# A change to a kernel

A Trainium2 kernel in raw Bass. Each change is traced through the code before it is run; then its result is given, and at the end why.

## The inputs

From the reference program:

~~~python
kernel_name = 'mk_conv_preact_d2_conv_nchw1024_r4_456f6f'
~~~

The reference program's inputs, by name, type and shape:

~~~text
x: float32 [16, 256, 32, 32]
L0_conv_W1: float32 [8, 16, 256]
L0_conv_b1: float32 [8, 16]
L0_conv_W2: float32 [8, 256, 16]
L0_conv_b2: float32 [8, 256]
L0_conv_Wg: float32 [8, 256]
L0_conv_bg: float32 [8]
L1_conv_in_proj_w: float32 [768, 256]
L1_conv_in_proj_b: float32 [768]
L1_conv_dw_w: float32 [256, 1, 3]
L1_conv_dw_b: float32 [256]
L1_conv_dbc_w: float32 [34, 256]
L1_conv_dbc_b: float32 [34]
L1_conv_A_log: float32 [2, 8]
L1_conv_Dparam: float32 [2]
L1_conv_mobius: float32 [2, 4]
L1_conv_out_proj_w: float32 [256, 256]
L1_conv_out_proj_b: float32 [256]
~~~

## The kernel

This version passes the check below. Parts that the changes do not touch are left out, as marked.

~~~python
import numpy as np
from contextlib import ExitStack
import concourse.bass as bass
from concourse import mybir
F32 = mybir.dt.float32
U32 = mybir.dt.uint32
ALU = mybir.AluOpType
ACT = mybir.ActivationFunctionType
AX = mybir.AxisListType
P = 128
B, C, IMG = 16, 256, 32
N = IMG * IMG
CT = C // P
H, S = 2, 8
E, R = 8, 16
NB = 2
PH = B // NB
NT = N // P
L = 16
CPT = P // L
NC = N // L
K1 = 1 + 2 * S
ROW = NB * (P + K1)
Q = NB * NT
HALF = 512
EPS = 1e-5
SEG, CUM, TOT = 0, Q * L, Q * L + Q
EEW = TOT + Q * CPT
# ... lines 29 to 36 left out
PRM_P, PRM_A, PRM_B, PRM_BIAS, PRM_W = 0, 2, 4, 6, 12
# ... lines 38 to 42 left out
    part = dict(
        ident=r == c, after=same & (r > c), upto=same & (r <= c), ones=np.ones((P, P)),
        group=((r // 8) == (c // 8)) / 8.0, before=c < r, notbefore=c >= r,
        fromstart=(r % L) <= c[:, :L], chunk=(r // L) == c[:, :CPT], causal=same & (c >= r),
        diag=(r % L) == c[:, :L],
        gridcol=np.concatenate([gx.reshape(NT, P).T, gy.reshape(NT, P).T], 1))
    table = np.concatenate([part[k].astype(np.float32) for k in CONST_WIDTHS], 1)
    return np.ascontiguousarray(table)
def build(nc, x_d, w1g_d, b1g_d, w2_d, b2_d, inw_d, inb_d, dww_d, dwb_d, dbcw_d, dbcb_d, alog_d,
          dpar_d, mob_d, outw_d, outb_d, const_d, out_d):
    with ExitStack() as ctx:
        def sb(name, width, dt=F32):
            return ctx.enter_context(nc.sbuf_tensor(name, [P, width], dt))
        def sem(name):
            return ctx.enter_context(nc.semaphore(name))
        def v(tensor, off, *dims, parts=P, p0=0):
            width = tensor.shape[1]
            assert off + sum(st_ * (n_ - 1) for st_, n_ in dims) < width if isinstance(off, int) else True, (tensor.name, off, dims)
            return bass.AP(tensor, p0 * width + off, [[width, parts]] + [list(d) for d in dims])
        xt_d = nc.dram_tensor("xt_scratch", [H * N, ROW], F32)
        yt_d = nc.dram_tensor("yt_scratch", [H * N, NB * P], F32)
        cd_d = nc.dram_tensor("cd_scratch", [H * N, S * NB], F32)
        cst = sb("cst", CONST_W)
        inw = sb("inw", CT * 3 * C)
        outw = sb("outw", CT * C)
        dbcw = sb("dbcw", CT * H * K1)
        small = sb("small", 96)
        xb = [sb("xb0", NB * CT * N), sb("xb1", NB * CT * N)]
        wsc = sb("wsc", NB * CT * 2 * C)
        xs = sb("xs", CT * (N + 2))
        xf = sb("xf", CT * N)
        stage = sb("stage", NT * H * ROW)
        xp = sb("xp", H * NT * ROW)
        crow = sb("crow", H * NT * L * S * NB)
        big = sb("big", S * EEW + S * Q * L)
# ... lines 78 to 86 left out
        ch = sb("ch", 4 * 2 * P)
        gt = sb("gt", NB * CT * N)
        rs = sb("rs", NB * CT * N)
        prm = sb("prm", B * PRM_W)
        pcur = sb("pcur", 2 * NB * PRM_W)
        idx = sb("idx", H * NT, U32)
        W_OFF = S * EEW
        INB, DWW, DWB, OUTB, DBCB, ANEG, DPAR, MOB = 0, 6, 12, 14, 16, 50, 66, 68
        pj = [ctx.enter_context(nc.psum_tensor(f"pj{i}", [P, HALF], F32)) for i in range(4)]
        tp = [ctx.enter_context(nc.psum_tensor(f"tp{i}", [P, HALF], F32)) for i in range(2)]
        sg = ctx.enter_context(nc.psum_tensor("sg", [P, HALF], F32))
        st = ctx.enter_context(nc.psum_tensor("st", [P, HALF], F32))
        def const(name, *dims, off=0, parts=P):
            width = CONST_WIDTHS[name]
            return v(cst, CONST_AT[name] + off, *(dims or ((1, width),)), parts=parts)
        weights_in = sem("weights_in")
        x_in = [[sem(f"x_in{par}{b}") for b in range(NB)] for par in range(2)]
        out_stored = [[sem(f"out_stored{par}{b}") for b in range(NB)] for par in range(2)]
# ... lines 105 to 111 stand in the diff
        stats_done_a = sem("stats_done_a")
        setup_v = sem("setup_v")
        setup_a = sem("setup_a")
        setup_p = sem("setup_p")
        setup_g = sem("setup_g")
# ... lines 117 to 130 stand in the diff
        sp_a = sem("sp_a")
        r_ready = sem("r_ready")
        sg_full = sem("sg_full")
# ... lines 134 to 137 left out
        m_step = sem("m_step")
        mblk_ready = sem("mblk_ready")
        st_full = sem("st_full")
# ... lines 141 to 154 stand in the diff
            eng.wait_ge(semaphore, value)
        def first(i):
            return isinstance(i, int) and i == 0
        def last_phase(i):
            return isinstance(i, int) and i == PH - 1
# ... lines 160 to 165 left out
        def x_view(par, b, ct, off=0, n=N):
            return v(xb[par], (b * CT + ct) * N + off, (1, n))
        x_dram = x_d.rearrange("b (t p) n -> p b t n", p=P)
        out_dram = out_d.rearrange("b (t p) n -> p b t n", p=P)
        block = ctx.enter_context(nc.Block())
        @block.sync
        def _(sp):
            def bcast(src, n):
                return bass.AP(src.tensor, 0, [[0, P], [1, n]])
            def load_x(i, par, b):
                at = i * NB + b
# ... lines 177 to 195 left out
            sp.dma_start(v(xp, 272, (1, 136), parts=1), b1g_d).then_inc(weights_in, 16)
            sp.dma_start(v(xp, 408, (1, C)), w2_d).then_inc(weights_in, 16)
            sp.dma_start(v(xp, 664, (1, C), parts=E), b2_d).then_inc(weights_in, 16)
            for i in range(2, PH + 2):
                sp.wait_ge(stats_done, i - 1)
                sp.wait_ge(stats_done_a, i - 1)
                for b in range(NB):
                    load_x(i % PH, i % 2, b)
            def load_rows(i):
                sp.wait_ge(rows_scattered, 256 * (i + 1))
                if first(i):
                    sp.wait_ge(params_ready, 1)
                else:
# ... lines 209 to 222 stand in the diff
                    sp.dma_start(bass.AP(yt_d, h * N * NB * P, [[NB * P, P], [P * NB * P, NT], [1, NB * P]]),
# ... lines 224 to 239 stand in the diff
                cycle(t * 2 + 2, 0, t + 1, True)
            for i in range(PH - 3, PH):
                cycle(i, i % 2, i // 2, i < PH - 2)
            for par in range(2):
                for b in range(NB):
                    sp.wait_ge(out_stored[par][b], 16 * (PH // 2))
        @block.gpsimd
        def _(pool):
            pool.wait_ge(params_ready, 1)
            def hold(semaphore, value):
                if isinstance(value, int) and value <= 0:
# ... lines 251 to 275 stand in the diff
                        k = h * NT + nt
# ... lines 277 to 294 stand in the diff
                        last = nc.gpsimd.tensor_tensor(
                            v(big, W_OFF + (s * Q + b * NT) * L, (L, NT), (1, L)),
# ... lines 297 to 323 stand in the diff
            def did(ins):
                ins.then_inc(setup_a, 1)
            act.wait_ge(weights_in, 16 * 16)
            did(nc.scalar.activation(v(small, ANEG, (1, 16)), v(small, ANEG, (1, 16)), ACT.Exp))
            act.wait_ge(setup_v, V_MOB)
            did(nc.scalar.activation(v(small, MOB + 10, (1, 2)), v(small, MOB + 8, (1, 2)), ACT.Sqrt))
            act.wait_ge(setup_g, 1)
            for k in range(4):
                last = nc.scalar.copy(v(crow, k * HALF, (1, HALF)), pj[k][:, :])
            did(last)
            for i in range(PH):
                act.wait_ge(x_in[i % 2][1], 16 * (i // 2 + 1))
# ... lines 336 to 339 left out
                nc.scalar.activation(v(gt, N, (1, N)), src, ACT.Square, accum_out=v(rs, 408 + i, (1, 1))).then_inc(stats_done_a, 1)
# ... lines 341 to 343 left out
            did(nc.scalar.activation(v(bc8, 0, (1, E), parts=B), v(bc8, 0, (1, E), parts=B), ACT.Exp,
                                     bias=v(bc8, 140, (1, 1), parts=B), accum_out=v(bc8, 141, (1, 1), parts=B)))
            act.wait_ge(setup_p, P_EXPERT)
            did(nc.scalar.activation(v(dts, 96, (1, 32)), v(tp[1], 0, (1, 32)), ACT.Exp, scale=-1.0))
            act.wait_ge(setup_v, V_VAR2)
            did(nc.scalar.activation(v(dts, 0, (1, 32)), v(dts, 0, (1, 32)), ACT.Sqrt))
# ... lines 350 to 365 stand in the diff
                    nc.scalar.activation(v(xf, ot * N, (1, N)), v(xf, ot * N, (1, N)), ACT.Silu,
                                         bias=v(small, DWB + ot, (1, 1))).then_inc(xf_ready, 1)
            def softplus(i):
# ... lines 369 to 372 left out
            def decays(i, h):
                act.wait_ge(sg_full, i * H + h + 1)
                if h == 0:
                    wait(act, y_full, i * Y_U)
                else:
                    act.wait_ge(w_ready, i * H + h)
                    act.wait_ge(hs_ready, (i * H + h) * NB * S)
                for s in range(S):
# ... lines 381 to 417 stand in the diff
                        act.wait_ge(o_full, i * O_U + k + 1)
                        nc.scalar.activation(v(rs, (b * CT + ot) * N + nt * HALF, (1, HALF)), pj[k % 4][:, :], ACT.Silu,
                                             bias=v(small, OUTB + ot, (1, 1))).then_inc(o_drained, 1)
# ... lines 421 to 444 stand in the diff
            n = [0]
            def link(ins):
                n[0] += 1
# ... lines 448 to 510 left out
                nc.vector.scalar_tensor_tensor(v(mblk, 2 * (N - P), (1, P)), span(lo, hi), mine, const("before"), ALU.is_le, ALU.mult, accum_out=count(2))
# ... lines 512 to 527 left out
            U = CT * B
            MEAN, SQ, T = 1024, 1024 + U, 1024 + 2 * U
# ... lines 530 to 598 left out
            nc.vector.tensor_copy(per_image(PRM_B), v(dts, 192, (B, CT), (1, B)))
            dve.wait_ge(setup_p, 6)
            link(nc.vector.tensor_tensor(v(prm, PRM_BIAS, (1, 6), (PRM_W, B)), v(tp[1], 0, (B, 6), (1, B)),
                                         v(small, INB, (1, 6), (0, B)), ALU.add))
            nc.vector.memset(v(m16, 0, (1, 1)), 0.0).then_inc(params_ready, 1)
# ... lines 604 to 610 stand in the diff
            def convolve(i, b):
                for ot in range(CT):
                    step = (i * NB + b) * CT * 3 + ot * 3
                    dve.wait_ge(a_drained, i * A_U + b * 4 + ot * 2 + 2)
                    wait(dve, x_full, (i * NB + b) * NT)
                    dst = v(xf, ot * N, (1, N))
                    tap = lambda k: v(xs, ot * (N + 2) + k, (1, N))
                    wt = lambda k: v(small, DWW + ot * 3 + k, (1, 1))
                    nc.vector.tensor_scalar(dst, tap(0), wt(0), None, ALU.mult).then_inc(conv_step, 1)
# ... lines 620 to 635 stand in the diff
            def part(h, off):
                return h * NT * ROW + NB * P + off
            def softplus(i):
# ... lines 639 to 641 left out
                wait(dve, sg_full, i * H)
                for h in range(H):
                    raw = v(xp, part(h, 0), (1, NB), (ROW, NT))
                    last = nc.vector.scalar_tensor_tensor(v(dts, AXO + h * Q, (NT, NB), (1, NT)), raw, -1.0, raw, ALU.mult, ALU.max)
                last.then_inc(sp_v, 1)
# ... lines 647 to 703 left out
            def token_weights(i, h):
# ... lines 705 to 707 left out
                nc.vector.tensor_tensor(W, W, v(bc8, DB, (1, S), (S, Q), (0, L)), ALU.mult).then_inc(m_step, 1)
                dve.wait_ge(m_step, ih * 3 + 1)
                nc.vector.tensor_reduce(m16[:, :], v(big, W_OFF, (1, Q * L), (Q * L, S)), AX.X, ALU.add).then_inc(m_step, 1)
                dve.wait_ge(m_step, ih * 3 + 2)
                nc.vector.scalar_tensor_tensor(v(m16, 0, (L, Q), (1, L)), const("diag", (0, Q), (1, L)),
                                               v(small, DPAR + h, (1, 1)), v(m16, 0, (L, Q), (1, L)),
                                               ALU.mult, ALU.add).then_inc(m_step, 1)
                dve.wait_ge(m_step, ih * 3 + 3)
# ... lines 716 to 740 stand in the diff
                    dve.wait_ge(o_drained, i * O_U + b * 4 + ot * 2 + 2)
                    nc.vector.tensor_tensor(x_view(par, b, ot), x_view(par, b, ot), v(rs, (b * CT + ot) * N, (1, N)),
                                            ALU.add).then_inc(out_ready, 1)
            def cycle(i, par, half):
                more = not last_phase(i)
# ... lines 746 to 777 stand in the diff
            U = CT * B
            MEAN, T = 1024, 1024 + 2 * U
            pe.wait_ge(weights_in, 16 * 16)
            pe.wait_ge(setup_v, V_DIAG)
            for k in range(4):
                last = nc.tensor.matmul(pj[k][:, :], const("ones"), v(big, k * HALF, (1, HALF)), start=True, stop=True)
            last.then_inc(setup_g, 1)
            pe.wait_ge(setup_v, V_STATS)
            nc.tensor.matmul(v(tp[0], 0, (1, 2 * U)), const("group"), v(rs, MEAN, (1, 2 * U)), start=True, stop=True).then_inc(setup_p, 1)
# ... lines 787 to 804 left out
            for ot in range(6):
                for ct in range(CT):
                    last = nc.tensor.matmul(v(tp[1], ot * B, (1, B)), v(inw, ct * 3 * C + ot * P, (1, P)),
# ... lines 808 to 810 left out
            def pj_slot(k, own, own_base, before):
                if k < 4:
                    if before:
                        wait(pe, before[0], before[1] - 3 + k)
                else:
                    pe.wait_ge(own, own_base + k - 3)
                return pj[k % 4]
            def tp_slot(k, own, own_base, before):
                if k < 2:
                    if before:
                        wait(pe, before[0], before[1] - 1 + k)
# ... lines 822 to 836 stand in the diff
                    o = tp_slot(nt, x_drained, i * X_U + b * NT, before)
                    tile = lambda ct: v(xf, ct * N + nt * P, (1, P))
                    for ct in range(CT):
                        nc.tensor.transpose(v(o, ct * P, (1, P)), tile(ct), const("ident"))
                    for ct in range(CT):
                        last = nc.tensor.matmul(v(o, 2 * P, (1, H * K1)), tile(ct), v(dbcw, ct * H * K1, (1, H * K1)),
                                                start=(ct == 0), stop=(ct == CT - 1))
                    last.then_inc(x_full, 1)
            def segments(i, h):
                wait(pe, ee_ready, i * H + h)
                nc.tensor.matmul(v(sg, SEG, (1, Q * L)), const("after"), v(rseg, h * Q * L, (1, Q * L)), start=True, stop=True)
# ... lines 848 to 852 left out
            def chunk_sums(i, h, b):
                wait(pe, hs_ready, ((i * H + h) * NB + b) * S)
                pe.wait_ge(blk_ready, (i * H + h) * 2 + 1)
                for g in range(NT):
                    last = nc.tensor.matmul(v(st, g * CPT * S, (1, CPT * S)), x_rows(h, b, g),
                                            v(bblk, (b * NT + g) * CPT * S, (1, CPT * S)), start=True, stop=True)
                last.then_inc(st_full, 1)
            def turn(i, h, k, before):
                b, gp = divmod(k, 4)
                o = tp_slot(k, t_drained, i * T_U + h * 8, before)
                if gp == 0:
                    pe.wait_ge(blk_ready, (i * H + h) * 2 + 2)
                    pe.wait_ge(hs_ready, ((i * H + h) * NB + b + 1) * S)
                nc.tensor.transpose(v(o, 0, (1, P)), v(cblk, (b * NT + 2 * gp) * CPT * S, (1, P)), const("ident"))
                nc.tensor.transpose(v(o, P, (1, P)), v(hs, (b * (NC + 1) + 2 * gp * CPT) * S, (1, P)), const("ident")).then_inc(t_full, 1)
            def result(i, h, k, before):
                b, gp = divmod(k, 4)
                u = h * 8 + k
                if gp == 0:
                    pj_slot(2 * b + 1, None, None, before)
                    pe.wait_ge(mblk_ready, i * H + h + 1)
                pe.wait_ge(t_drained, i * T_U + u + 1)
                for e in range(2):
                    g = 2 * gp + e
                    d = v(pj[2 * b + e], gp * P, (1, P))
                    nc.tensor.matmul(d, v(mblk, (b * NT + g) * P, (1, P)), x_rows(h, b, g), start=True, stop=False)
                    half_rows = dict(parts=64, p0=64 * e)
                    last = nc.tensor.matmul(d, v(ch, (u % CH) * 2 * P, (1, P), **half_rows),
# ... lines 881 to 906 stand in the diff
                    last.then_inc(y_full, 1)
            def output(i, before):
# ... lines 909 to 915 stand in the diff
                                                v(gt, (b * CT + h) * N + nt * HALF, (1, HALF)), start=(h == 0), stop=(h == CT - 1))
# ... lines 917 to 951 stand in the diff
V_STATS = 63
V_VAR1 = 67
# ... lines 954 to 979 left out
        inw=by_tile(w[L1 + "in_proj_w"].T),
# ... lines 981 to 1001 left out
~~~

## The check

Each version is built for the chip and then run in the instruction-level simulator with its race detector on. The run must end, and the outputs must be finite and agree with the reference within bounds. A version can fail by a data race, a semaphore race, a deadlock, NaN or inf, wrong values, a read of memory that it has not written, or a refusal by the build. The simulator fills memory that was never written with NaN and refuses most reads of bytes that still belong to an earlier tile. The race detector takes semaphore waits and drains, with what follows from them, as order. Queue order serves between TensorE's matmuls and transposes, except in the row-tile case below; on another engine it does not order a compute instruction's write after an earlier compute instruction's read, whatever the distance. It also counts as data races, when nothing orders them, two engines on one PSUM bank and 32-partition quadrant, reads included; two matmuls from different row tiles of one tiling mode into one bank and quadrant; and two Pool instructions in which different Q7 cores both read or both write the same 16 partitions, the cores being counted from each operand's start partition. A wait on an engine's compute instruction covers its earlier compute instructions. Most reads of SBUF or PSUM bytes last written under another tensor's name are refused, padding included.

## Change 1, to the kernel above

~~~diff
--- before.py
+++ after.py
@@ -105,7 +105,7 @@
         rows_scattered = sem("rows_scattered")
         rows_in = sem("rows_in")
         c_stored = sem("c_stored")
-        crow_in = sem("crow_in")
+        crow_in = [sem(f"crow_in{h}") for h in range(H)]
         y_stored = sem("y_stored")
         y_gathered = sem("y_gathered")
         stats_done = sem("stats_done")
@@ -117,14 +117,17 @@
         params_ready = sem("params_ready")
         pcur_ready = sem("pcur_ready")
         wa_ready = sem("wa_ready")
-        wc_ready = sem("wc_ready")
+        wg_ready = sem("wg_ready")
+        wr_ready = sem("wr_ready")
         a_full, a_drained = sem("a_full"), sem("a_drained")
         g_full, g_drained = sem("g_full"), sem("g_drained")
+        e_full, e_drained = sem("e_full"), sem("e_drained")
         o_full, o_drained = sem("o_full"), sem("o_drained")
         r_drained = sem("r_drained")
         x_full, x_drained = sem("x_full"), sem("x_drained")
         t_full, t_drained = sem("t_full"), sem("t_drained")
         y_full, y_drained = sem("y_full"), sem("y_drained")
+        stage_ready = sem("stage_ready")
         conv_step = sem("conv_step")
         xf_ready = sem("xf_ready")
         sp_v = sem("sp_v")
@@ -141,14 +144,14 @@
         hs_ready = sem("hs_ready")
         ch_used = sem("ch_used")
         g_ready = sem("g_ready")
-        z_half = sem("z_half")
         z_ready = sem("z_ready")
         x1_ready = sem("x1_ready")
         out_ready = sem("out_ready")
         pool_passed = sem("pool_passed")
-        A_U, R_U, G_U, O_U = NB * 4, H * NB * 2, NB * 8, NB * 4
+        A_U, R_U, G_U, E_U, O_U = NB * 4, H * NB * 2, NB * 4, NB * 4, NB * 4
         X_U, T_U, Y_U = NB * NT, H * NB * NT // 2, NB * H * 2
         CH = 4
+        AHEAD = 2
         def wait(eng, semaphore, value):
             if isinstance(value, int) and value <= 0:
                 return
@@ -209,14 +212,22 @@
                     sp.wait_ge(ch_used, T_U * i)
                 sp.dma_start(v(xp, 0, (ROW, H * NT), (1, ROW)),
                              bass.AP(xt_d, 0, [[ROW, P], [P * ROW, H * NT], [1, ROW]])).then_inc(rows_in, 16)
+            def store_c(i):
                 sp.wait_ge(rows_in, 16 * (i + 1))
                 sp.dma_start(bass.AP(cd_d, 0, [[S * NB, P], [P * S * NB, H * NT], [1, S * NB]]),
                              v(xp, NB * (P + 1 + S), (ROW, H * NT), (1, S * NB))).then_inc(c_stored, 16)
+            def load_c(i):
                 sp.wait_ge(c_stored, 16 * (i + 1))
-                for c in range(CPT):
-                    run = L * S * NB
-                    sp.dma_start(v(crow, 0, (run, H * NT), (1, run), parts=L, p0=c * L),
-                                 bass.AP(cd_d, c * run, [[0, L], [CPT * run, H * NT], [1, run]])).then_inc(crow_in, 16)
+                run = L * S * NB
+                for h in range(H):
+                    for c in range(CPT):
+                        sp.dma_start(v(crow, h * NT * run, (run, NT), (1, run), parts=L, p0=c * L),
+                                     bass.AP(cd_d, (h * NT * CPT + c) * run, [[0, L], [CPT * run, NT], [1, run]])).then_inc(crow_in[h], 16)
+            def store_out(i, par, b):
+                sp.wait_ge(out_ready, (i * NB + b + 1) * CT)
+                at = i * NB + b
+                dst = out_dram[:, at:at + 1] if isinstance(at, int) else out_dram[:, bass.ds(at, 1)]
+                sp.dma_start(dst, v(xb[par], b * CT * N, (CT * N, 1), (N, CT), (1, N))).then_inc(out_stored[par][b], 16)
             def cycle(i, par, half, more):
                 for h in range(H):
                     sp.wait_ge(r_drained, i * R_U + (h + 1) * 4)
@@ -224,16 +235,19 @@
                                  v(rs, h * NT * NB * P, (NB * P, NT), (1, NB * P))).then_inc(y_stored, 16)
                 if not last_phase(i):
                     load_rows(i + 1)
-                for b in range(NB):
-                    sp.wait_ge(out_ready, (i * NB + b + 1) * CT)
-                    at = i * NB + b
-                    dst = out_dram[:, at:at + 1] if isinstance(at, int) else out_dram[:, bass.ds(at, 1)]
-                    sp.dma_start(dst, v(xb[par], b * CT * N, (CT * N, 1), (N, CT), (1, N))).then_inc(out_stored[par][b], 16)
+                store_out(i, par, 0)
+                if not last_phase(i):
+                    store_c(i + 1)
+                store_out(i, par, 1)
+                if not last_phase(i):
+                    load_c(i + 1)
                 if more:
                     for b in range(NB):
                         sp.wait_ge(out_stored[par][b], 16 * (half + 1))
                         load_x(i + 2, par, b)
             load_rows(0)
+            store_c(0)
+            load_c(0)
             cycle(0, 0, 0, True)
             with sp.Fori(0, (PH - 4) // 2) as t:
                 cycle(t * 2 + 1, 1, t, True)
@@ -251,25 +265,26 @@
                     return
                 pool.wait_ge(semaphore, value)
                 pool.sem_inc(pool_passed, 1)
-            def scaled(i, par, b, col, n, ready):
+            def scaled(par, b, slot, col, ready):
                 for ct in range(CT):
-                    last = nc.gpsimd.tensor_scalar(v(wsc, (b * CT + ct) * 2 * C, (1, n)), v(inw, ct * 3 * C + col, (1, n)),
+                    last = nc.gpsimd.tensor_scalar(v(wsc, (b * CT + ct) * 2 * C + slot * C, (1, C)), v(inw, ct * 3 * C + col, (1, C)),
                                                    v(pcur, (par * NB + b) * PRM_W + PRM_P + ct, (1, 1)), 0.0,
                                                    ALU.mult, ALU.add)
                 last.then_inc(ready, 1)
-            def weights_a(i, par):
-                hold(pcur_ready, i + 1)
+            def weights_x(i, par, b):
                 if not first(i):
-                    hold(g_full, G_U * (i - 1))
+                    hold(g_full, (i - 1) * G_U + (b + 1) * 4)
+                scaled(par, b, 0, 0, wa_ready)
+            def weights_gate(i, par, b):
+                hold(a_full, i * A_U + (b + 1) * 4)
+                scaled(par, b, 0, 2 * C, wg_ready)
+            def weights_residual(i, par):
+                hold(e_full, i * E_U)
                 for b in range(NB):
-                    scaled(i, par, b, 0, C, wa_ready)
-            def weights_g(i, par):
-                hold(a_full, A_U * (PH if last_phase(i) else i + 2))
-                for b in range(NB):
-                    scaled(i, par, b, C, 2 * C, wc_ready)
-            def scatter(i):
-                for nt in range(NT):
-                    hold(x_drained, i * X_U + NT + nt + 1)
+                    scaled(par, b, 1, C, wr_ready)
+            def scatter(i, tiles):
+                for nt in tiles:
+                    hold(stage_ready, i * NT + nt + 1)
                     if nt == 0:
                         hold(rows_in, 16 * i)
                     for h in range(H):
@@ -277,18 +292,19 @@
                         pool.indirect_dma_start(
                             out=xt_d.ap(), out_offset=bass.IndirectOffsetOnAxis(ap=idx[:, k:k + 1], axis=0),
                             in_=v(stage, (nt * H + h) * ROW, (1, ROW)), in_offset=None).then_inc(rows_scattered, 16)
-            def gather(i):
-                hold(y_stored, 32 * (i + 1))
-                hold(mblk_ready, H * (i + 1))
-                hold(hs_ready, H * NB * S * (i + 1))
-                for h in range(H):
-                    for nt in range(NT):
-                        k = h * NT + nt
-                        pool.indirect_dma_start(
-                            out=v(big, k * NB * P, (1, NB * P)), out_offset=None, in_=yt_d.ap(),
-                            in_offset=bass.IndirectOffsetOnAxis(ap=idx[:, k:k + 1], axis=0)).then_inc(y_gathered, 16)
+            def gather(i, h):
+                hold(y_stored, 32 * i + 16 * (h + 1))
+                if h == 0:
+                    hold(mblk_ready, H * (i + 1))
+                    hold(hs_ready, H * NB * S * (i + 1))
+                for nt in range(NT):
+                    k = h * NT + nt
+                    pool.indirect_dma_start(
+                        out=v(big, k * NB * P, (1, NB * P)), out_offset=None, in_=yt_d.ap(),
+                        in_offset=bass.IndirectOffsetOnAxis(ap=idx[:, k:k + 1], axis=0)).then_inc(y_gathered, 16)
             def weigh(i, h):
                 hold(ee_ready, i * H + h + 1)
+                hold(crow_in[h], 16 * CPT * (i + 1))
                 hold(m_step, (i * H + h) * 3)
                 for s in range(S):
                     for b in range(NB):
@@ -297,27 +313,42 @@
                             v(big, s * EEW + SEG + b * NT * L, (L, NT), (1, L)),
                             v(crow, h * NT * L * S * NB + s * NB + b, (L * S * NB, NT), (S * NB, L)), ALU.mult)
                 last.then_inc(w_ready, 1)
-            def residual(i, par):
-                for b in range(NB):
-                    hold(g_full, i * G_U + (b + 1) * 8)
-                    for ct in range(CT):
-                        o = (par * NB + b) * PRM_W
-                        last = nc.gpsimd.tensor_scalar(x_view(par, b, ct), x_view(par, b, ct), v(pcur, o + PRM_A + ct, (1, 1)),
-                                                       v(pcur, o + PRM_B + ct, (1, 1)), ALU.mult, ALU.add)
-                    last.then_inc(x1_ready, 1)
+            def residual(i, par, b):
+                hold(e_full, i * E_U + 6 + 2 * b)
+                for ct in range(CT):
+                    o = (par * NB + b) * PRM_W
+                    last = nc.gpsimd.tensor_scalar(x_view(par, b, ct), x_view(par, b, ct), v(pcur, o + PRM_A + ct, (1, 1)),
+                                                   v(pcur, o + PRM_B + ct, (1, 1)), ALU.mult, ALU.add)
+                last.then_inc(x1_ready, 1)
             def cycle(i, par, half):
-                if not last_phase(i):
-                    weights_a(i + 1, 1 - par)
-                hold(crow_in, 16 * CPT * (i + 1))
+                more = not last_phase(i)
+                if more:
+                    hold(pcur_ready, i + 2)
+                    weights_x(i + 1, 1 - par, 0)
                 weigh(i, 0)
+                if more:
+                    weights_x(i + 1, 1 - par, 1)
+                weights_residual(i, par)
                 weigh(i, 1)
-                weights_g(i, par)
-                if not last_phase(i):
-                    scatter(i + 1)
-                gather(i)
-                residual(i, par)
-            weights_a(0, 0)
-            scatter(0)
+                if more:
+                    weights_gate(i + 1, 1 - par, 0)
+                    weights_gate(i + 1, 1 - par, 1)
+                gather(i, 0)
+                if more:
+                    scatter(i + 1, range(0, 2))
+                gather(i, 1)
+                if more:
+                    scatter(i + 1, range(2, 6))
+                residual(i, par, 0)
+                if more:
+                    scatter(i + 1, range(6, NT))
+                residual(i, par, 1)
+            hold(pcur_ready, 1)
+            for b in range(NB):
+                weights_x(0, 0, b)
+            for b in range(NB):
+                weights_gate(0, 0, b)
+            scatter(0, range(NT))
             phases(pool, cycle)
         @block.scalar
         def _(act):
@@ -350,16 +381,15 @@
             act.wait_ge(params_ready, 1)
             def bias(par, b, ot):
                 return v(pcur, (par * NB + b) * PRM_W + PRM_BIAS + ot, (1, 1))
-            def project(i, par, b):
+            def project(i, par, b, ot):
                 act.wait_ge(pcur_ready, i + 1)
-                for ot in range(CT):
-                    if b or not first(i):
-                        act.wait_ge(conv_step, (i * NB + b - 1) * CT * 3 + (ot + 1) * 3)
-                    for nt in range(2):
-                        k = b * 4 + ot * 2 + nt
-                        act.wait_ge(a_full, i * A_U + k + 1)
-                        nc.scalar.activation(v(xs, ot * (N + 2) + 1 + nt * HALF, (1, HALF)), pj[k % 4][:, :], ACT.Silu,
-                                             bias=bias(par, b, ot)).then_inc(a_drained, 1)
+                if b or not first(i):
+                    act.wait_ge(conv_step, (i * NB + b - 1) * CT * 3 + (ot + 1) * 3)
+                for nt in range(2):
+                    k = b * 4 + ot * 2 + nt
+                    act.wait_ge(a_full, i * A_U + k + 1)
+                    nc.scalar.activation(v(xs, ot * (N + 2) + 1 + nt * HALF, (1, HALF)), pj[k % 4][:, :], ACT.Silu,
+                                         bias=bias(par, b, ot)).then_inc(a_drained, 1)
             def convolved(i, b):
                 for ot in range(CT):
                     act.wait_ge(conv_step, (i * NB + b) * CT * 3 + (ot + 1) * 3)
@@ -381,37 +411,57 @@
                     last = nc.scalar.activation(v(big, s * EEW, (1, EEW)), v(sg, 0, (1, EEW)), ACT.Exp,
                                                 scale=v(small, ANEG + h * S + s, (1, 1)))
                 last.then_inc(ee_ready, 1)
+            def rows_out(i, b):
+                if b == 0:
+                    wait(act, rows_scattered, 256 * i)
+                for nt in range(NT):
+                    act.wait_ge(x_full, i * X_U + b * NT + nt + 1)
+                    o = nt * H * ROW
+                    nc.scalar.copy(v(stage, o + b * P, (ROW, H), (1, P)), v(tp[nt % 2], 0, (P, H), (1, P)))
+                    nc.scalar.copy(v(stage, o + NB * P + b, (ROW, H), (NB, K1)),
+                                   v(tp[nt % 2], 2 * P, (K1, H), (1, K1))).then_inc(x_drained, 1)
+            def turned(i, h, ks):
+                for k in ks:
+                    u = h * 8 + k
+                    act.wait_ge(t_full, i * T_U + u + 1)
+                    wait(act, ch_used, i * T_U + u + 1 - CH)
+                    nc.scalar.copy(v(ch, (u % CH) * 2 * P, (1, 2 * P)), v(tp[u % 2], 0, (1, 2 * P))).then_inc(t_drained, 1)
+            def result(i, h, b):
+                if h == 0 and b == 0:
+                    wait(act, out_ready, i * NB * CT)
+                act.wait_ge(ch_used, i * T_U + (h * NB + b) * 4 + 4)
+                for e in range(2):
+                    k = (h * NB + b) * 2 + e
+                    nc.scalar.copy(v(rs, (h * NT + e) * NB * P + b * P, (2 * NB * P, 4), (1, P)),
+                                   v(pj[k % 4], 0, (P, 4), (1, P))).then_inc(r_drained, 1)
             def results(i, h):
-                if h == 0:
-                    wait(act, out_ready, i * NB * CT)
+                turned(i, h, range(0, 4 + AHEAD))
+                result(i, h, 0)
+                turned(i, h, range(4 + AHEAD, 8))
+                result(i, h, 1)
+            def gate(i, par, units):
+                for k in units:
+                    b, ct, nt = k // 4, k // 2 % 2, k % 2
+                    if k == 0:
+                        wait(act, o_full, i * O_U)
+                    act.wait_ge(g_full, i * G_U + k + 1)
+                    nc.scalar.activation(v(gt, (b * CT + ct) * N + nt * HALF, (1, HALF)), pj[k % 4][:, :], ACT.Silu,
+                                         bias=bias(par, b, 4 + ct)).then_inc(g_drained, 1)
+            def gate_again(i):
                 for b in range(NB):
-                    act.wait_ge(ch_used, i * T_U + (h * NB + b) * 4 + 4)
-                    for e in range(2):
-                        k = (h * NB + b) * 2 + e
-                        nc.scalar.copy(v(rs, (h * NT + e) * NB * P + b * P, (2 * NB * P, 4), (1, P)),
-                                       v(pj[k % 4], 0, (P, 4), (1, P))).then_inc(r_drained, 1)
-            def gate_and_residual(i, par, b):
-                if b == 0:
-                    wait(act, o_full, i * O_U)
-                for ct in range(CT):
-                    for nt in range(2):
-                        k = b * 8 + ct * 2 + nt
-                        act.wait_ge(g_full, i * G_U + k + 1)
-                        nc.scalar.activation(v(gt, (b * CT + ct) * N + nt * HALF, (1, HALF)), pj[k % 4][:, :], ACT.Silu,
-                                             bias=bias(par, b, 4 + ct)).then_inc(g_drained, 1)
-                    act.wait_ge(g_drained, i * G_U + b * 8 + ct * 2 + 2)
-                    g = v(gt, (b * CT + ct) * N, (1, N))
-                    nc.scalar.activation(g, g, ACT.Silu).then_inc(g_ready, 1)
-                if b == 0:
-                    act.wait_ge(y_stored, 32 * (i + 1))
-                for ct in range(CT):
-                    for nt in range(2):
-                        k = b * 8 + 4 + ct * 2 + nt
-                        act.wait_ge(g_full, i * G_U + k + 1)
-                        nc.scalar.activation(v(rs, (b * CT + ct) * N + nt * HALF, (1, HALF)), pj[k % 4][:, :], ACT.Silu,
-                                             bias=bias(par, b, 2 + ct)).then_inc(g_drained, 1)
+                    for ct in range(CT):
+                        act.wait_ge(g_drained, i * G_U + b * 4 + ct * 2 + 2)
+                        g = v(gt, (b * CT + ct) * N, (1, N))
+                        nc.scalar.activation(g, g, ACT.Silu).then_inc(g_ready, 1)
+            def residual(i, par):
+                act.wait_ge(y_stored, 32 * (i + 1))
+                for k in range(E_U):
+                    ct, b, nt = k // 4, k // 2 % 2, k % 2
+                    act.wait_ge(e_full, i * E_U + k + 1)
+                    nc.scalar.activation(v(rs, (b * CT + ct) * N + nt * HALF, (1, HALF)), pj[k % 4][:, :], ACT.Silu,
+                                         bias=bias(par, b, 2 + ct)).then_inc(e_drained, 1)
             def output(i, b):
-                act.wait_ge(z_ready, (i * NB + b + 1) * 4)
+                act.wait_ge(z_ready, i * 4 + 3 + b)
                 for ot in range(CT):
                     for nt in range(2):
                         k = b * 4 + ot * 2 + nt
@@ -421,24 +471,33 @@
             def cycle(i, par, half):
                 more = not last_phase(i)
                 softplus(i)
-                if more:
-                    project(i + 1, 1 - par, 0)
+                gate(i, par, range(0, 2))
                 decays(i, 0)
+                gate(i, par, range(2, 8))
+                if more:
+                    project(i + 1, 1 - par, 0, 0)
+                decays(i, 1)
+                if more:
+                    project(i + 1, 1 - par, 0, 1)
+                results(i, 0)
                 if more:
                     convolved(i + 1, 0)
-                    project(i + 1, 1 - par, 1)
-                decays(i, 1)
-                results(i, 0)
+                    for ot in range(CT):
+                        project(i + 1, 1 - par, 1, ot)
+                    rows_out(i + 1, 0)
+                gate_again(i)
+                results(i, 1)
                 if more:
                     convolved(i + 1, 1)
-                results(i, 1)
-                for b in range(NB):
-                    gate_and_residual(i, par, b)
+                    rows_out(i + 1, 1)
+                residual(i, par)
                 for b in range(NB):
                     output(i, b)
             for b in range(NB):
-                project(0, 0, b)
+                for ot in range(CT):
+                    project(0, 0, b, ot)
                 convolved(0, b)
+                rows_out(0, b)
             phases(act, cycle)
         @block.vector
         def _(dve):
@@ -604,7 +663,7 @@
             def take_params(i, par):
                 if not (isinstance(i, int) and i < 2):
                     dve.wait_ge(x1_ready, (i - 1) * NB)
-                    dve.wait_ge(g_drained, (i - 1) * G_U)
+                    dve.wait_ge(e_drained, (i - 1) * E_U)
                 src = (v(prm, i * NB * PRM_W, (1, NB * PRM_W)) if isinstance(i, int)
                        else prm[:, bass.ds(i * (NB * PRM_W), NB * PRM_W)])
                 nc.vector.tensor_copy(v(pcur, par * NB * PRM_W, (1, NB * PRM_W)), src).then_inc(pcur_ready, 1)
@@ -620,16 +679,11 @@
                     for k in (1, 2):
                         dve.wait_ge(conv_step, step + k)
                         nc.vector.scalar_tensor_tensor(dst, tap(k), wt(k), dst, ALU.mult, ALU.add).then_inc(conv_step, 1)
-            def rows_out(i, b):
-                if b == 0:
-                    wait(dve, rows_scattered, 256 * i)
+            def add_bias(i):
                 for nt in range(NT):
-                    k = b * NT + nt
-                    dve.wait_ge(x_full, i * X_U + k + 1)
-                    o = nt * H * ROW
-                    nc.vector.tensor_copy(v(stage, o + b * P, (ROW, H), (1, P)), v(tp[k % 2], 0, (P, H), (1, P)))
-                    nc.vector.tensor_tensor(v(stage, o + NB * P + b, (ROW, H), (NB, K1)), v(tp[k % 2], 2 * P, (K1, H), (1, K1)),
-                                            v(small, DBCB, (K1, H), (1, K1)), ALU.add).then_inc(x_drained, 1)
+                    dve.wait_ge(x_drained, i * X_U + NT + nt + 1)
+                    d = v(stage, nt * H * ROW + NB * P, (ROW, H), (NB, K1), (1, NB))
+                    nc.vector.tensor_tensor(d, d, v(small, DBCB, (K1, H), (1, K1), (0, NB)), ALU.add).then_inc(stage_ready, 1)
             HQ = H * Q
             AXO, UO, WO, LO, MO, DO = 0, 32, 64, 96, 128, 192
             DB, DBE, CS = 0, Q * S, 2 * Q * S
@@ -716,25 +770,20 @@
                 wait(dve, ch_used, ih * 8)
                 nc.vector.tensor_tensor(v(mblk, 0, (P, Q), (L, CPT), (1, L)), v(m16, 0, (L, Q), (0, CPT), (1, L)),
                                         const("causal", (0, Q), (L, CPT), (1, L)), ALU.mult).then_inc(mblk_ready, 1)
-            def turned(i, h):
-                for k in range(8):
-                    u = h * 8 + k
-                    dve.wait_ge(t_full, i * T_U + u + 1)
-                    wait(dve, ch_used, i * T_U + u + 1 - CH)
-                    nc.vector.tensor_copy(v(ch, (u % CH) * 2 * P, (1, 2 * P)), v(tp[u % 2], 0, (1, 2 * P))).then_inc(t_drained, 1)
-            def gated(i, b):
-                for h in range(H):
+            def gated(i, h):
+                for b in range(NB):
                     dve.wait_ge(g_ready, (i * NB + b) * CT + h + 1)
+                    o = (b * CT + h) * N
                     for nq in range(2):
-                        k = (b * H + h) * 2 + nq
+                        k = (h * NB + b) * 2 + nq
                         dve.wait_ge(y_full, i * Y_U + k + 1)
-                        o = (b * CT + h) * N + nq * HALF
-                        nc.vector.tensor_tensor(v(gt, o, (1, HALF)), v(tp[k % 2], 0, (1, HALF)), v(gt, o, (1, HALF)),
-                                                ALU.mult).then_inc(y_drained, 1)
-                        dve.wait_ge(y_drained, i * Y_U + k + 1)
-                        dve.wait_ge(g_drained, i * G_U + b * 8 + 4 + h * 2 + nq + 1)
-                        nc.vector.tensor_tensor(v(gt, o, (1, HALF)), v(gt, o, (1, HALF)), v(rs, o, (1, HALF)),
-                                                ALU.add).then_inc(z_ready, 1)
+                        half_gate = v(gt, o + nq * HALF, (1, HALF))
+                        nc.vector.tensor_tensor(half_gate, v(tp[k % 2], 0, (1, HALF)), half_gate, ALU.mult).then_inc(y_drained, 1)
+                for b in range(NB):
+                    o = (b * CT + h) * N
+                    dve.wait_ge(y_drained, i * Y_U + h * 4 + b * 2 + 2)
+                    dve.wait_ge(e_drained, i * E_U + h * 4 + b * 2 + 2)
+                    nc.vector.tensor_tensor(v(gt, o, (1, N)), v(gt, o, (1, N)), v(rs, o, (1, N)), ALU.add).then_inc(z_ready, 1)
             def output(i, par, b):
                 dve.wait_ge(x1_ready, i * NB + b + 1)
                 for ot in range(CT):
@@ -746,32 +795,27 @@
                 if more:
                     take_params(i + 1, 1 - par)
                 softplus(i)
-                if more:
-                    convolve(i + 1, 0)
                 factors(i, 0)
                 scans(i, 0, 0)
                 scans(i, 0, 1)
                 token_weights(i, 0)
                 if more:
-                    rows_out(i + 1, 0)
-                turned(i, 0)
-                if more:
-                    convolve(i + 1, 1)
+                    convolve(i + 1, 0)
                 factors(i, 1)
                 scans(i, 1, 0)
                 scans(i, 1, 1)
                 token_weights(i, 1)
                 if more:
-                    rows_out(i + 1, 1)
-                turned(i, 1)
-                gated(i, 0)
-                gated(i, 1)
-                output(i, par, 0)
-                output(i, par, 1)
+                    convolve(i + 1, 1)
+                    add_bias(i + 1)
+                for h in range(H):
+                    gated(i, h)
+                for b in range(NB):
+                    output(i, par, b)
             take_params(0, 0)
             for b in range(NB):
                 convolve(0, b)
-                rows_out(0, b)
+            add_bias(0)
             phases(dve, cycle)
         @block.tensor
         def _(pe):
@@ -822,15 +866,18 @@
                 else:
                     pe.wait_ge(own, own_base + k - 1)
                 return tp[k % 2]
-            def project(i, par, half, b, before):
-                pe.wait_ge(x_in[par][b], 16 * (PH // 2 + half + 1))
-                pe.wait_ge(wa_ready, i * NB + b + 1)
-                for k in range(4):
+            def part(o, par, b, slot, ot, nt):
+                for ct in range(CT):
+                    last = nc.tensor.matmul(o[:, :], v(wsc, (b * CT + ct) * 2 * C + slot * C + ot * P, (1, P)),
+                                            x_view(par, b, ct, nt * HALF, HALF), start=(ct == 0), stop=(ct == CT - 1))
+                return last
+            def project(i, par, half, b, before, units=range(4)):
+                for k in units:
+                    if k == 0:
+                        pe.wait_ge(x_in[par][b], 16 * (PH // 2 + half + 1))
+                        pe.wait_ge(wa_ready, i * NB + b + 1)
                     o = pj_slot(k, a_drained, i * A_U + b * 4, before)
-                    for ct in range(CT):
-                        last = nc.tensor.matmul(o[:, :], v(wsc, (b * CT + ct) * 2 * C + (k // 2) * P, (1, P)),
-                                                x_view(par, b, ct, (k % 2) * HALF, HALF), start=(ct == 0), stop=(ct == CT - 1))
-                    last.then_inc(a_full, 1)
+                    part(o, par, b, 0, k // 2, k % 2).then_inc(a_full, 1)
             def rows(i, b, before):
                 pe.wait_ge(xf_ready, (i * NB + b + 1) * CT)
                 for nt in range(NT):
@@ -881,26 +928,28 @@
                                             v(ch, (u % CH) * 2 * P + P, (1, P), **half_rows), start=False, stop=True)
                 last.then_inc(ch_used, 1)
             def results(i, h, before_t, before_r):
-                ahead = 2
-                for k in range(ahead):
+                for k in range(AHEAD):
                     turn(i, h, k, before_t)
                 for k in range(8):
-                    if k + ahead < 8:
-                        turn(i, h, k + ahead, before_t)
+                    if k + AHEAD < 8:
+                        turn(i, h, k + AHEAD, before_t)
                     result(i, h, k, before_r)
-            def gate_and_residual(i, par, b, before):
-                pe.wait_ge(wc_ready, i * NB + b + 1)
-                for k in range(8):
-                    ot = (k // 2 + 2) % 4
-                    o = pj_slot(k if b == 0 else k + 8, g_drained, i * G_U, before)
-                    for ct in range(CT):
-                        last = nc.tensor.matmul(o[:, :], v(wsc, (b * CT + ct) * 2 * C + ot * P, (1, P)),
-                                                x_view(par, b, ct, (k % 2) * HALF, HALF), start=(ct == 0), stop=(ct == CT - 1))
-                    last.then_inc(g_full, 1)
-            def turn_back(i, before):
-                pe.wait_ge(y_gathered, 256 * (i + 1))
-                for k in range(Y_U):
-                    b, h, nq = k // 4, k // 2 % 2, k % 2
+            def gate(i, par, units, before):
+                for k in units:
+                    b = k // 4
+                    if k % 4 == 0:
+                        pe.wait_ge(wg_ready, i * NB + b + 1)
+                    o = pj_slot(k, g_drained, i * G_U, before)
+                    part(o, par, b, 0, k // 2 % 2, k % 2).then_inc(g_full, 1)
+            def residual(i, par, before):
+                pe.wait_ge(wr_ready, (i + 1) * NB)
+                for k in range(E_U):
+                    o = pj_slot(k, e_drained, i * E_U, before)
+                    part(o, par, k // 2 % 2, 1, k // 4, k % 2).then_inc(e_full, 1)
+            def turn_back(i, h, before):
+                pe.wait_ge(y_gathered, 256 * i + 128 * (h + 1))
+                for k in range(h * 4, h * 4 + 4):
+                    b, nq = k // 2 % 2, k % 2
                     o = tp_slot(k, y_drained, i * Y_U, before)
                     for e in range(4):
                         last = nc.tensor.transpose(v(o, e * P, (1, P)), v(big, (h * NT + nq * 4 + e) * NB * P + b * P, (1, P)), const("ident"))
@@ -909,7 +958,7 @@
                 for k in range(O_U):
                     b, ot, nt = k // 4, k // 2 % 2, k % 2
                     if k % 4 == 0:
-                        pe.wait_ge(z_ready, (i * NB + b + 1) * 4)
+                        pe.wait_ge(z_ready, i * 4 + 3 + b)
                     o = pj_slot(k, o_drained, i * O_U, before)
                     for h in range(CT):
                         last = nc.tensor.matmul(o[:, :], v(outw, h * C + ot * P, (1, P)),
@@ -917,35 +966,45 @@
                     last.then_inc(o_full, 1)
             def cycle(i, par, half):
                 more = not last_phase(i)
-                next_half = half + par
-                before_a = (a_drained, A_U) if first(i) else (o_drained, i * O_U)
-                a_all = (a_drained, (i + 2) * A_U)
-                before_x = (x_drained, X_U) if first(i) else (y_drained, i * Y_U)
-                if more:
-                    project(i + 1, 1 - par, next_half, 0, before_a)
+                nxt = (i + 1, 1 - par, half + par)
+                before_g = (a_drained, A_U) if first(i) else (o_drained, i * O_U)
+                before_t = (x_drained, X_U) if first(i) else (y_drained, i * Y_U)
+                g_all = (g_drained, (i + 1) * G_U)
+                gate(i, par, range(0, 2), before_g)
                 pe.wait_ge(r_ready, i * 2 + 2)
                 segments(i, 0)
-                if more:
-                    project(i + 1, 1 - par, next_half, 1, (a_drained, (i + 1) * A_U + 4))
+                gate(i, par, range(2, 5), before_g)
                 chunk_sums(i, 0, 0)
                 segments(i, 1)
+                gate(i, par, range(5, 7), before_g)
                 chunk_sums(i, 0, 1)
-                if more:
-                    rows(i + 1, 0, before_x)
-                results(i, 0, (x_drained, (i + 1) * X_U + NT) if more else (y_drained, i * Y_U),
-                        a_all if more else (o_drained, i * O_U))
+                gate(i, par, range(7, 8), before_g)
+                if more:
+                    project(*nxt, 0, g_all)
+                results(i, 0, before_t, (a_drained, (i + 1) * A_U + 4) if more else g_all)
+                r_half = (r_drained, i * R_U + 4)
+                if more:
+                    project(*nxt, 1, r_half, range(0, 2))
                 chunk_sums(i, 1, 0)
+                if more:
+                    project(*nxt, 1, r_half, range(2, 4))
                 chunk_sums(i, 1, 1)
-                if more:
-                    rows(i + 1, 1, (t_drained, i * T_U + 8))
-                results(i, 1, (x_drained, (i + 2) * X_U) if more else (t_drained, i * T_U + 8), (r_drained, i * R_U + 4))
-                gate_and_residual(i, par, 0, (r_drained, (i + 1) * R_U))
-                gate_and_residual(i, par, 1, None)
-                turn_back(i, (t_drained, (i + 1) * T_U))
-                output(i, (g_drained, (i + 1) * G_U))
+                t_half = (t_drained, i * T_U + 8)
+                if more:
+                    rows(i + 1, 0, t_half)
+                results(i, 1, (x_drained, (i + 1) * X_U + NT) if more else t_half,
+                        (a_drained, (i + 2) * A_U) if more else r_half)
+                t_all = (t_drained, (i + 1) * T_U)
+                if more:
+                    rows(i + 1, 1, t_all)
+                before_y = (x_drained, (i + 2) * X_U) if more else t_all
+                turn_back(i, 0, before_y)
+                residual(i, par, (r_drained, (i + 1) * R_U))
+                turn_back(i, 1, None)
+                output(i, (e_drained, (i + 1) * E_U))
             project(0, 0, 0, 0, None)
+            rows(0, 0, None)
             project(0, 0, 0, 1, (a_drained, 4))
-            rows(0, 0, None)
             rows(0, 1, (x_drained, NT))
             phases(pe, cycle)
 V_MOB = 6
~~~

### Trace

1. The hunks in order.
- Semaphores: `crow_in` becomes one per h. `wc_ready` splits into `wg_ready`/`wr_ready`, and `e_full`/`e_drained`/`stage_ready` are added. G_U=8, E_U=8, AHEAD=2.
- SP: `load_rows` splits into `load_rows`, `store_c` and `load_c` (xp, cd_d, crow). `store_out` is interleaved with them.
- Pool: wsc slot 0 holds x weights, then gate weights; slot 1 holds residual weights. `scatter` goes by tiles on `stage_ready`. `gather(i, h)` waits on `y_stored` per h. `weigh` waits on `crow_in[h]`.
- ACT: takes over `rows_out` and `turned`. The gate moves early (pj, gt), and residual gets its own counts (pj, rs).
- DVE: `add_bias` in stage. `turned` and `rows_out` are gone. `gated` goes per h, and z is one add of N columns.
- PE: `gate`, `residual` and `turn_back(i, h)` replace the old units, with a new order in pj and tp.

2. wsc slots. Can x weights for phase 1, b=0, overwrite gate weights still in use? `weights_x` holds `g_full` at (1-1)*8+4=4, which is PE gate units 0..3 of phase 0. b=1 holds 8. Gate weights of phase 1 hold `a_full` 8+4=12 and then 16. Residual weights hold `e_full` 8i. In the prologue, b=0 and b=1 x weights go first, then gate weights hold `a_full` 4 and 8. Each reader is covered.

3. pj banks. Gate units 0..3 wait `o_drained` 8i-3+k (`a_drained` 8-3+k in phase 0), and unit 4 waits `g_drained` 8i+1. The next project, b=0, waits `g_drained` 8(i+1)-3+k: k=0 needs 5 in phase 0, which is unit 4 on bank 0. `results(i, 0)` calls `pj_slot(1)` and `pj_slot(3)`, giving `a_drained` 10 and 12 in phase 0, so banks 0,1 and then all four are drained. Project b=1 waits `r_drained` 1..4, in bank order. Residual waits `r_drained` 8(i+1)-3+k, and output waits `e_drained` likewise. No bank is taken early.

4. tp banks. In phase 0, turns 0 and 1 wait `x_drained` 15 and 16. `rows(1, 0)` waits `t_drained` 7 and 8. Turns of h=1 wait `x_drained` 23 and 24. `rows(1, 1)` waits `t_drained` 15 and 16, and `turn_back` waits `x_drained` 31 and 32. `turn_back(i, 1)` starts at k=4 and so waits `y_drained` 8i+3. Since ACT increments `x_drained` on its second copy, the first is covered too.

5. Does moving `turned` to ACT block? PE issues turns 0 and 1, and is two ahead after that. ACT copies 0..5, where u=4 needs `ch_used` 1 and u=5 needs 2. Result 3 follows turn 5. Then ACT `result(i, h, 0)` needs `ch_used` 4, and turns 6 and 7 are drained next. PE result 4 needs only `before` and `mblk_ready`. Turn 6 needs `t_drained` 5 and turn 7 needs 6. No cycle.

6. Which DVE waits left with `turned`? The old DVE waited `t_full` up to 8 for h=0 before `factors(i, 1)`, so PE had finished reading cblk and hs. Now `convolve(i + 1, 0)` waits only `a_drained` from a project that precedes `results(i, 0)`. hs of h=1 needs `chunk_sums(i, 1, 0)`, which PE queues after `results(i, 0)`, if scans waits `st_full`. For cblk, the lines of `factors` are left out, so a wait there can be neither confirmed nor excluded. This stays open.

7. `add_bias`. It waits `x_drained` 16i+8+nt+1, so both images' copies are in stage. The operands have dims (ROW,2),(2,17),(1,2) against bias (17,2),(1,17),(0,2): 68 elements each, three free dims, as the mblk multiply has, and both in SBUF. Column NB*P + 2k + b receives bias k. Scatter then holds `stage_ready` 8i+nt+1. ACT's next `rows_out` waits `rows_scattered` 256 per phase, 16 DMAs of 16. This closes.

8. z counts. The order is (h0,b0), (h0,b1), (h1,b0), (h1,b1). Output b waits 4i+3+b, which gives 3 for b=0 with both h present and 4 for b=1. Residual units k = 4ct+2b+nt give `e_drained` 8i+4h+2b+2, the right pair. The next gate waits `o_full` 8i before gt is reused. ACT residual waits `y_stored` 32(i+1) before it overwrites rs. This closes.

9. crow. `load_c` issues per h CPT=8 DMAs on `crow_in[h]`, and `weigh` holds 16*8*(i+1), the full count of its own semaphore. `load_c(i+1)` comes after `out_ready` for b=1, behind `x1_ready`, behind Pool's `weigh(i, 1)`. The full count and the order hold.

10. `y_stored`. SP runs `for h in range(H)`: wait `r_drained` 8i+4(h+1), then the store with `.then_inc(y_stored, 16)`. Pool has `hold(y_stored, 32 * i + 16 * (h + 1))`. In phase 0, `gather(0, 0)` waits 16, and stores h=0 and h=1 both increment this one semaphore. Is the h=1 store issued only after h=0 has landed? SP's only wait between them is `r_drained` 8. Its producers are ACT `result(0, 1, b)`, fed by `ch_used`, `t_drained` and `mblk_ready`. None waits on `y_stored`: ACT's wait on it is in `residual`, after `results(i, 1)`, and Pool's wait is the gather itself. So both stores can be in flight.

11. The Trainium skill's DMA page says a DMA's 16 is a count of engines that finish independently, completion is not FIFO per issuing engine, and two DMAs in flight on one semaphore can fill each other's count. The value 16 can therefore be reached with parts of both stores. The before version waited 32, the sum of both, which has no such ambiguity. Does a later hold rescue it? `mblk_ready` 2 and `hs_ready` say nothing of DMA completion, and if anything they let the h=1 store get under way. The gather of h=0 rows would then read yt_d unordered with the store.

12. `y_gathered` has the same shape. Gather h=0 issues 8 DMAs (128) and gather h=1 another 8. Pool between them waits `stage_ready`, `rows_in` and `y_stored` 32, none of which waits for the first gather to land. PE waits `y_gathered` 256i+128 in `turn_back(i, 0)`, which gathers of h=1 can help to meet. The old wait was 256(i+1). The per-h split of `crow_in` avoids this fault; `y_stored` and `y_gathered` were not split.

13. Remaining deadlock look. SP issues both y stores before it waits for `rows_scattered`. Pool needs `stage_ready` for phase i+1, from DVE `add_bias` placed before `gated`, and ACT's `rows_out` precedes `residual`. PE `rows(i + 1, 1)` precedes `turn_back`. No cycle in the printed lines.

14. Weighing. The certain finding is the intermediate wait on a semaphore shared by two unordered DMAs, first at `gather(0, 0)` with `y_stored` 16, then at `y_gathered` 128. It exists in phase 0 on every schedule as an ordering defect. The cblk overwrite would be met earlier and would be a data race, but rests on unseen lines. The forecast is a semaphore race.

Verdict before the run: it fails with a semaphore race (chance of passing: 17 in 100).

### Result

The version failed with a semaphore race.

~~~text
SemaphoreRace: SP (I-129) increments semaphore 114:y_stored from 16 to 32 and is not ordered after Pool (I-557)'s wait for it >= 16, which can be met by SP (I-127) (incremented it to 16) and also by this update: on hardware the wait may pass after either.
~~~

## Trying a fix

Steps 10 and 11 found it: SP I-127 and I-129 are the h=0 and h=1 stores on `y_stored`, and Pool I-557 is the hold for 16 in `gather(0, 0)`. Step 12's `y_gathered` 128 is the same slip. One semaphore per h supplies full counts for both.

~~~diff
--- before.py
+++ after.py
@@ -107,6 +107,6 @@
         c_stored = sem("c_stored")
         crow_in = [sem(f"crow_in{h}") for h in range(H)]
-        y_stored = sem("y_stored")
-        y_gathered = sem("y_gathered")
+        y_stored = [sem(f"y_stored{h}") for h in range(H)]
+        y_gathered = [sem(f"y_gathered{h}") for h in range(H)]
         stats_done = sem("stats_done")
         stats_done_a = sem("stats_done_a")
@@ -233,5 +233,5 @@
                     sp.wait_ge(r_drained, i * R_U + (h + 1) * 4)
                     sp.dma_start(bass.AP(yt_d, h * N * NB * P, [[NB * P, P], [P * NB * P, NT], [1, NB * P]]),
-                                 v(rs, h * NT * NB * P, (NB * P, NT), (1, NB * P))).then_inc(y_stored, 16)
+                                 v(rs, h * NT * NB * P, (NB * P, NT), (1, NB * P))).then_inc(y_stored[h], 16)
                 if not last_phase(i):
                     load_rows(i + 1)
@@ -294,5 +294,5 @@
                             in_=v(stage, (nt * H + h) * ROW, (1, ROW)), in_offset=None).then_inc(rows_scattered, 16)
             def gather(i, h):
-                hold(y_stored, 32 * i + 16 * (h + 1))
+                hold(y_stored[h], 16 * (i + 1))
                 if h == 0:
                     hold(mblk_ready, H * (i + 1))
@@ -302,5 +302,5 @@
                     pool.indirect_dma_start(
                         out=v(big, k * NB * P, (1, NB * P)), out_offset=None, in_=yt_d.ap(),
-                        in_offset=bass.IndirectOffsetOnAxis(ap=idx[:, k:k + 1], axis=0)).then_inc(y_gathered, 16)
+                        in_offset=bass.IndirectOffsetOnAxis(ap=idx[:, k:k + 1], axis=0)).then_inc(y_gathered[h], 16)
             def weigh(i, h):
                 hold(ee_ready, i * H + h + 1)
@@ -455,5 +455,6 @@
                         nc.scalar.activation(g, g, ACT.Silu).then_inc(g_ready, 1)
             def residual(i, par):
-                act.wait_ge(y_stored, 32 * (i + 1))
+                for h in range(H):
+                    act.wait_ge(y_stored[h], 16 * (i + 1))
                 for k in range(E_U):
                     ct, b, nt = k // 4, k // 2 % 2, k % 2
@@ -948,5 +949,5 @@
                     part(o, par, k // 2 % 2, 1, k // 4, k % 2).then_inc(e_full, 1)
             def turn_back(i, h, before):
-                pe.wait_ge(y_gathered, 256 * i + 128 * (h + 1))
+                pe.wait_ge(y_gathered[h], 128 * (i + 1))
                 for k in range(h * 4, h * 4 + 4):
                     b, nq = k // 2 % 2, k % 2
~~~

Each h now adds 16 to its own `y_stored` and 8 × 16 = 128 to its own `y_gathered` per phase, and every wait asks for the full count. The next phase's increments follow these waits through `turn_back` and `results`. Two more semaphores are taken. The remaining risks are a left-out use of either name and the open `cblk` question of step 6. Chance of passing: 77 in 100.

The patched version passed the check.

The pass confirms that a semaphore per h removes the reported race and brings out no second fault, so the forecast's doubt about `cblk` did not show; the patched version was not run on a chip. It cures the fault: each partial wait is now a full count, at the cost of two semaphores, and the early per-h gathers and `turn_back` stay. The `y_gathered` hunks were not tested alone.

## Why change 1 failed

The message says that the wait for 16 may pass after either store. The Trainium skill's DMA page gives the reason: a DMA's 16 counts engines that finish independently, so two DMAs in flight can fill each other's count. Before the change, the wait for `32 * (i + 1)` asked for the sum of both stores, and `256 * (i + 1)` for the sum of all gathers. A chip could let the gather read yt_d rows that have not landed; how often is not run.

The trace in hindsight. Steps 10 and 11 decided it, and step 12 found the same fault in `y_gathered`; the patched version splits both.

Step 5 is false in "PE result 4 needs only `before` and `mblk_ready`". The code also has `pe.wait_ge(t_drained, i * T_U + u + 1)`, which is 5 in phase 0, h=0; ACT makes that copy in `turned(i, h, range(0, 4 + AHEAD))`, ahead of its wait for `ch_used` 4, so no cycle follows.

Step 6 is inexact in "waits only `a_drained`": `convolve(i + 1, 0)` also waits `x_full` 16(i+1), met by `rows(i, 1)`, and its own `conv_step`; none of these shows that PE has read cblk. The step rested on left-out lines of `factors`. The patched version changes nothing there, so the doubt about cblk is settled for the checker only.

To carry over. When a wait for the sum of several DMAs on one semaphore is split into earlier partial waits, check that each later DMA is ordered after that partial wait or after the increments that the wait counts, for example because its issuing engine has itself waited for the earlier DMAs' full count. Otherwise give each part its own semaphore. Do so for every semaphore whose wait is split in that way.
